# A change to a kernel

A Trainium2 kernel in raw Bass. Each change is traced through the code before it is run; then its result is given, and at the end why.

## The inputs

The reference program's inputs, by name, type and shape:

~~~text
L0_attn_x: float32 [4, 512, 128]
L0_attn_Wq: float32 [128, 128]
L0_attn_bq: float32 [128]
L0_attn_Wk: float32 [128, 128]
L0_attn_bk: float32 [128]
L0_attn_Wv: float32 [128, 128]
L0_attn_bv: float32 [128]
L0_ffn_W_enc: float32 [128, 256]
L0_ffn_b_enc: float32 [256]
L0_ffn_W_s2c: float32 [256, 64]
L0_ffn_b_s2c: float32 [64]
L0_ffn_Wr: float32 [64, 8]
L0_ffn_br: float32 [8]
L0_ffn_W1: float32 [8, 64, 128]
L0_ffn_b1: float32 [8, 128]
L0_ffn_W2: float32 [8, 128, 64]
L0_ffn_b2: float32 [8, 64]
L0_ffn_W_c2s: float32 [64, 256]
L0_ffn_b_c2s: float32 [256]
L0_ffn_W_dec: float32 [256, 128]
L0_ffn_b_dec: float32 [128]
L0_ffn_ln_g: float32 [128]
L0_ffn_ln_b: float32 [128]
~~~

## The kernel

This version passes the check below. Parts that the changes do not touch are left out, as marked.

~~~python
from contextlib import ExitStack
import concourse.bass as bass
from concourse import mybir
ALU = mybir.AluOpType
ACT = mybir.ActivationFunctionType
AX_X = mybir.AxisListType.X
F32 = mybir.dt.float32
BF16 = mybir.dt.bfloat16
# ... lines 9 to 15 stand in the diff
    W_enc, b_enc, W_s2c, b_s2c, Wr, br, W1, b1, W2, b2,
    W_c2s, b_c2s, W_dec, b_dec, ln_g, ln_b,
    out,
):
    B, S, D = x.shape
    H = W_enc.shape[1]
    M = W_s2c.shape[1]
    E = Wr.shape[1]
    EH = W1.shape[2]
    T = S // P
    TH = T // 2
    SH = S // 2
    HC = H // P
# ... lines 29 to 33 left out
    x_dram = x.rearrange("b (p t) d -> b p t d", t=T)
    out_dram = out.rearrange("b (p t) d -> b p t d", t=T)
    gates_dram = [nc.dram_tensor(f"gates{b}", [E, S], F32) for b in range(B)]
    with ExitStack() as ctx:
# ... lines 38 to 41 left out
        def sem(name):
            return ctx.enter_context(nc.semaphore(name))
        ident = sb("ident", [P, P])
        ones = sb("ones", [P, P])
        ones_bf = sb("ones_bf", [P, P], BF16)
# ... lines 47 to 50 left out
        w_qkv = sb("w_qkv", [P, 3, D])
        b_qk = sb("b_qk", [P, 2])
        bv_row = sb("bv_row", [1, D])
# ... lines 54 to 84 left out
        b_dec_stack = sb("b_dec_stack", [P, D], BF16)
        g_all = sb("g_all", [P, D])
        b_all = sb("b_all", [P, D])
        x_in = sb("x_in", [P, B, T, D])
        x_mid = sb("x_mid", [P, B, T, D])
        x_out = sb("x_out", [P, B, T, D])
# ... lines 91 to 122 left out
        z1 = sb("z1", [P, 2, T, D])
        z = sb("z", [P, 2, T, D])
        zn = sb("zn", [P, 2, T, D])
        LN_X, LN_ATT, LN_MID, LN_DEC, LN_Z = range(5)
        HALVES = [(0, TH), (TH, T)]
        def parts(n, b):
            if n in (LN_ATT, LN_MID):
# ... lines 130 to 135 stand in the diff
        stats = sb("stats", [P, 5, 2, T, 6])
        mean_var = sb("mean_var", [P, 5, 2, T, 2])
# ... lines 138 to 145 left out
        ps_t = psum("ps_t", [P, S])
        ps_a = psum("ps_a", [P, S])
        ps_o = psum("ps_o", [P, 2, S])
        ps_c = psum("ps_c", [P, 2, S])
        def xnT_halves(b):
            return [(ps_a, 0, S)] if b else [(ps_a, 0, SH), (ps_t, SH, S)]
# ... lines 152 to 159 left out
        def logit_banks(b):
            return ps_c if b == 0 else ps_o
        HIDDEN_BANKS = [(ps_s, ps_c, ps_s, ps_c), (ps_s, ps_c, ps_o, ps_s), (ps_o, ps_s, ps_o, ps_s)]
# ... lines 163 to 165 left out
        def spikes2_bank(b, h, c):
            return (ps_s if b == B - 1 and c else ps_c)[:, h, c * SH:(c + 1) * SH]
        def gates_bank(b):
# ... lines 169 to 180 stand in the diff
        d_s2c = sem("d_s2c")
        d_router = sem("d_router")
# ... lines 183 to 197 left out
        g_rstd = [sem(f"g_rstd{n}") for n in range(5)]
        g_mean = sem("g_mean")
        g_out = sem("g_out")
# ... lines 201 to 218 left out
        pe_h = sem("pe_h")
# ... lines 220 to 237 left out
        a_c2s = sem("a_c2s")
        a_dec_square = sem("a_dec_square")
        a_zn = sem("a_zn")
# ... lines 241 to 261 left out
        v_gate = sem("v_gate")
        v_gated = sem("v_gated")
# ... lines 264 to 277 stand in the diff
            for half in range(2):
                sp.dma_start(bias_rows[R_S2C:R_S2C + 1, half * M:(half + 1) * M], row(b_s2c)).then_inc(d_rows, 16)
            sp.dma_start(x_in[:, 1], x_dram[1]).then_inc(d_x[1][0], 16)
            sp.dma_start(w_s2c_raw[:, :, :], W_s2c.rearrange("(c p) m -> p c m", p=P)).then_inc(d_s2c, 16)
            sp.dma_start(w_enc[:, :], W_enc).then_inc(d_enc, 16)
            for half in range(2):
                sp.dma_start(w_r[half * M:(half + 1) * M], Wr).then_inc(d_router, 16)
            sp.dma_start(br_all[:, :], br.partition_broadcast(P)).then_inc(d_router, 16)
            sp.dma_start(w2[:, :, :], W2.rearrange("e h m -> h e m")).then_inc(d_w2, 16)
            sp.dma_start(b2_rows[:, :], b2).then_inc(d_w2, 16)
            sp.dma_start(w_dec_raw[:, :, :], W_dec.rearrange("(c p) d -> p c d", p=P)).then_inc(d_dec, 16)
            sp.dma_start(b_dec_row[:, :], row(b_dec)).then_inc(d_dec, 16)
            for half in range(2):
                sp.dma_start(w1[half * M:(half + 1) * M], W1.rearrange("e m h -> m e h")).then_inc(d_w1, 16)
            sp.dma_start(x_in[:, 2], x_dram[2]).then_inc(d_x[2][0], 16)
            for half in range(2):
                sp.dma_start(w_c2s[half * M:(half + 1) * M], W_c2s).then_inc(d_c2s, 16)
            sp.dma_start(g_all[:, :], ln_g.partition_broadcast(P)).then_inc(d_ln, 16)
            sp.dma_start(b_all[:, :], ln_b.partition_broadcast(P)).then_inc(d_ln, 16)
# ... lines 297 to 306 stand in the diff
                sp.dma_start(gates_dram[b].ap(), gateT[0:E, b % 2]).then_inc(d_gate_out, 16)
                sp.wait_ge(d_gate_out, 16 * (b + 1))
                if b >= 2:
                    sp.wait_ge(v_gated, E * (b - 1))
                for e in range(E):
                    sp.dma_start(gate_all[:, b % 2, e:e + 1],
# ... lines 313 to 319 left out
            sp.wait_ge(d_out, 16 * parts_done(LN_Z, B - 1, 1))
        @block.gpsimd
        def _(pool):
# ... lines 323 to 333 left out
            def inverse_std(n, b, i):
                t0, t1 = parts(n, b)[i]
                part = (slice(None), n, b % 2, slice(t0, t1))
                pool.wait_ge(v_veps[n], parts_done(n, b, i))
# ... lines 338 to 348 stand in the diff
                inverse_std(LN_X, 0, h)
            nc.gpsimd.memset(ones_bf[:, :], 1.0).then_inc(g_ones, 1)
            for h in range(2):
                inverse_std(LN_X, 1, h)
            pool.wait_ge(d_s2c, 16)
            nc.gpsimd.tensor_scalar(w_s2c[:, :, :], w_s2c_raw[:, :, :], 0.5, None, ALU.mult).then_inc(g_s2c, 1)
            nc.gpsimd.memset(b1_diag[:, :, :], 0.0).then_inc(g_zero_rows, 1)
            nc.gpsimd.memset(b_dec_stack[:, :], 0.0).then_inc(g_zero_rows, 1)
# ... lines 357 to 364 left out
            for h in range(2):
                inverse_std(LN_ATT, 1, h)
                inverse_std(LN_MID, 1, h)
            inverse_std(LN_X, 3, 0)
            for b in range(2):
                m = b + 2
                inverse_std(LN_ATT, m, 0)
                inverse_std(LN_MID, m, 0)
                if b >= 1:
# ... lines 374 to 396 stand in the diff
                act.wait_ge(pe_wa, 1)
                nc.scalar.activation(w_a[:, :], ps_c[:, 1, 0:D], ACT.Identity, scale=SCALE / P ** 2).then_inc(a_wa, 1)
            def xnT_out(b):
                for i, (bank, s0, s1) in enumerate(xnT_halves(b)):
# ... lines 401 to 403 left out
                    nc.scalar.activation(xnT[:, b % 2, s0:s1], bank[:, s0:s1], ACT.Identity,
                                         bias=ones[:, 0:1]).then_inc(a_xnT, 1)
            def y_out(b):
                for i, (bank, s0, s1) in enumerate(y_halves(b)):
                    act.wait_ge(pe_y, b + i + (b > 0) + 1)
                    nc.scalar.activation(yT[:, b % 2, s0:s1], bank[:, s0:s1], ACT.Identity).then_inc(a_y, 1)
# ... lines 410 to 413 left out
            def exps(b, t):
                act.wait_ge(v_max, T * b + t + 1)
                nc.scalar.activation(probs[:, b % 2, t], ps_s[:, t % 2], ACT.Exp, bias=neg_max[:, b % 2, t:t + 1],
                                     accum_out=prob_sum[:, b % 2, t:t + 1]).then_inc(a_exp, 1)
# ... lines 418 to 429 left out
            def spike(b, c):
                act.wait_ge(pe_enc, HC * b + c + 1)
                nc.scalar.activation(spikes[:, b % 2, c], enc_bank(b, c), ACT.Tanh,
                                     bias=bias_half[:, c:c + 1], scale=0.5).then_inc(a_enc, 1)
# ... lines 434 to 448 left out
            def moe_out(b):
                act.wait_ge(pe_moe, b + 1)
                nc.scalar.activation(moeT[:, b % 2], ps_t[:, 0:SH], ACT.Identity).then_inc(a_moe, 1)
            def spike2(b, c):
                act.wait_ge(pe_c2s, b + 1)
                nc.scalar.activation(spikes2[:, b % 2, c].rearrange("p (h s) -> p h s", h=2),
                                     ps_c[:, :, c * SH:(c + 1) * SH], ACT.Tanh,
                                     bias=bias_half[:, HC + c:HC + c + 1], scale=0.5).then_inc(a_c2s, 1)
            def spike2_last(h, c):
                b = B - 1
                act.wait_ge(pe_c2s, b + c + 1)
                nc.scalar.activation(spikes2[:, b % 2, c, h * SH:(h + 1) * SH], spikes2_bank(b, h, c),
                                     ACT.Tanh, bias=bias_half[:, HC + c:HC + c + 1], scale=0.5).then_inc(a_c2s, 1)
            def dec_square(b, i):
                if b == B - 1:
                    act.wait_ge(pe_dec, parts_done(LN_DEC, b, i))
                else:
                    act.wait_ge(v_z1, parts_done(LN_DEC, b, i))
                for t in range(*parts(LN_DEC, b)[i]):
# ... lines 468 to 489 stand in the diff
            xnT_out(0)
            y_out(0)
            exps(0, 0)
            exps(0, 1)
# ... lines 494 to 516 left out
            spike(0, 0)
            spike(0, 1)
            attn_squares(1, 1)
            xnT_out(2)
# ... lines 521 to 532 stand in the diff
                pT_out(m, 0)
                if b >= 1:
                    second_exp(b)
                exps(m, 2)
                pT_out(m, 1)
                gate_out(b)
                exps(m, 3)
# ... lines 540 to 546 left out
                if b >= 1:
                    dec_square(b - 1, 0)
# ... lines 549 to 551 left out
                hT_out(n)
                spike(n, 0)
# ... lines 554 to 603 stand in the diff
                    pe.wait_ge(a_y, 2)
                elif b == 2:
# ... lines 606 to 612 stand in the diff
                    mm.then_inc(pe_xnT, 1)
            def project_y(b):
                if b == 0:
                    pe.wait_ge(a_wa, 1)
                for i, (bank, s0, s1) in enumerate(y_halves(b)):
                    pe.wait_ge(a_xnT, b + i + (b > 0) + 1)
                    nc.tensor.matmul(bank[:, s0:s1], w_a[:, :], xnT[:, b % 2, s0:s1],
# ... lines 620 to 630 left out
            def scores(b, t):
                if b == 0 and t == 0:
                    pe.wait_ge(a_xnT, 2)
                if b == 0:
                    pe.wait_ge(a_y, t // TH + 1)
# ... lines 636 to 657 left out
            def attend(b, t):
                pe.wait_ge(a_pT, T * b + t + 1)
                if t == 0:
                    pe.wait_ge(a_v, b + 1)
                if b >= 1 and t % TH == 0:
                    pe.wait_ge(v_mid, T * (b - 1) + t + TH)
                if b == B - 1 and t == 0:
                    pe.wait_ge(v_logit, B - 2)
                for k in range(T):
                    mm = nc.tensor.matmul(attn_out(t), probsT[:, b % 2, t, k], v[:, b % 2, k],
                                          start=(k == 0), stop=(k == T - 1))
                if t % TH == TH - 1:
                    mm.then_inc(pe_o, 1)
# ... lines 671 to 702 left out
            def route(b):
                pe.wait_ge(a_cont, b + 1)
                if b == 0:
                    pe.wait_ge(d_router, 48)
                for u in range(TH):
                    for h in range(2):
                        half = slice(h * M, (h + 1) * M)
                        mm = nc.tensor.matmul(logit_banks(b)[:, h, u * E:(u + 1) * E],
                                              cont[half, b % 2, u * P:(u + 1) * P], w_r[half, :], start=True, stop=True)
# ... lines 712 to 717 stand in the diff
            def hidden_pair(b, p):
                if b == 0 and p == 0:
                    pe.wait_ge(d_w1, 32)
                if b < 2:
                    if p == 1:
                        pe.wait_ge(a_gT, b + 1)
                        if b == 1:
                            pe.wait_ge(v_z1, b)
                            pe.wait_ge(a_dec_square, T * b)
                    if p >= 2:
                        pe.wait_ge(v_gated, E * b + 2 * (p - 1))
                elif b == 2:
                    if p == 0:
# ... lines 731 to 737 stand in the diff
                    else:
                        pe.wait_ge(v_gated, E * b + 2)
                else:
                    pe.wait_ge(v_gated, (E * 2 + 6, E * 3, E * 3 + 2, E * 3 + 4)[p])
                for e in range(2 * p, 2 * p + 2):
                    for h in range(2):
                        half = slice(h * M, (h + 1) * M)
                        mm = nc.tensor.matmul(hidden_banks(b, e)[:, h], w1[half, e], cont[half, b % 2],
                                              start=True, stop=True)
                mm.then_inc(pe_h, 1)
            def expert_biases(b):
                pe.wait_ge(a_gT, b + 1)
                if b == 0:
                    pe.wait_ge(v_b2, 1)
# ... lines 752 to 757 stand in the diff
                    nc.tensor.matmul(ps_t[h * M:(h + 1) * M, 0:SH], b2_plus[:, :], gateT[:, b % 2, h * SH:(h + 1) * SH],
                                     start=True, stop=False)
            def expert_out(b, e):
                pe.wait_ge(v_gated, E * b + e + 1)
                for h in range(2):
                    mm = nc.tensor.matmul(ps_t[h * M:(h + 1) * M, 0:SH], w2[:, e], gated[:, e, h * SH:(h + 1) * SH],
# ... lines 764 to 766 left out
            def to_spikes(b):
                pe.wait_ge(a_moe, b + 1)
# ... lines 769 to 775 stand in the diff
                        half = slice(h * M, (h + 1) * M)
# ... lines 777 to 780 left out
            def decode(b, t):
                if b == 0 and t == 0:
# ... lines 783 to 798 stand in the diff
            project_v(0)
# ... lines 800 to 808 stand in the diff
            turn_probs(0, 2)
            attend(0, 1)
            pe.wait_ge(g_s2c, 1)
            for h in range(2):
                for c in range(HC):
                    mm = nc.tensor.matmul(ps_c[h * M:(h + 1) * M, 1, 0:1], w_s2c[:, c], ones[:, 0:1],
# ... lines 815 to 830 left out
            nc.tensor.matmul(ps_c[:, 0, 0:D], ones[0:1, :], b_dec_mid0[:, :], start=False, stop=True).then_inc(pe_bdec, 1)
# ... lines 832 to 853 left out
            for b in range(2):
# ... lines 855 to 858 left out
                if b >= 1:
                    decode(b - 1, 0)
                    decode(b - 1, 1)
                attend(m, 0)
# ... lines 863 to 881 stand in the diff
                expert_biases(b)
                expert_out(b, 0)
                expert_out(b, 1)
                hidden_pair(b, 2)
                expert_out(b, 2)
                expert_out(b, 3)
                hidden_pair(b, 3)
# ... lines 889 to 899 left out
                to_spikes(b)
# ... lines 901 to 916 stand in the diff
            hidden_pair(2, 3)
# ... lines 918 to 921 left out
            hidden_pair(3, 0)
# ... lines 923 to 938 left out
            for h in range(2):
                pe.wait_ge(a_c2s, HC * (B - 1) + HC * (h + 1))
# ... lines 941 to 943 left out
        def _(dve):
            def statistics(n, b, i, source):
                t0, t1 = parts(n, b)[i]
                part = slice(t0, t1)
                for t in range(t0, t1):
                    nc.vector.bn_stats(stats[:, n, b % 2, t], source(t)).then_inc(v_stats[n], 1)
                for t in range(t0, t1):
                    dve.wait_ge(v_stats[n], T * b + t + 1)
                    nc.vector.bn_aggr(mean_var[:, n, b % 2, t], stats[:, n, b % 2, t]).then_inc(v_mv[n], 1)
                dve.wait_ge(v_mv[n], T * b + t1)
                nc.vector.tensor_scalar(var_eps[:, n, b % 2, part], mean_var[:, n, b % 2, part, 1], EPS, None,
                                        ALU.add).then_inc(v_veps[n], 1)
            def normed(n, b, i, source, result, done):
                t0, t1 = parts(n, b)[i]
                dve.wait_ge(g_rstd[n], parts_done(n, b, i))
                for t in range(t0, t1):
                    nc.vector.tensor_scalar(result(t), source(t), mean_var[:, n, b % 2, t, 0:1], inv(n, b, t),
# ... lines 961 to 970 stand in the diff
            def row_max(b, t):
# ... lines 972 to 974 left out
            def attn_var(b, h):
                dve.wait_ge(a_exp, T * b + TH * (h + 1))
                part = slice(TH * h, TH * (h + 1))
                nc.vector.scalar_tensor_tensor(eps_term[:, b % 2, part], prob_sum[:, b % 2, part], EPS,
                                               prob_sum[:, b % 2, part], ALU.mult, ALU.mult).then_inc(v_epst, 1)
                dve.wait_ge(v_epst, 2 * b + h + 1)
                dve.wait_ge(a_square, T * b + TH * (h + 1))
                nc.vector.scalar_tensor_tensor(var_eps[:, LN_ATT, b % 2, part], square_sum[:, b % 2, part], 1.0 / D,
                                               eps_term[:, b % 2, part], ALU.mult,
                                               ALU.add).then_inc(v_veps[LN_ATT], 1)
            def mid_stats(b, h):
                dve.wait_ge(g_rstd[LN_ATT], parts_done(LN_ATT, b, h))
                for t in range(TH * h, TH * (h + 1)):
                    nc.vector.scalar_tensor_tensor(x_mid[:, b, t], attn_out(t), inv(LN_ATT, b, t), x_in[:, b, t],
                                                   ALU.mult, ALU.add).then_inc(v_mid, 1)
                dve.wait_ge(v_mid, T * b + TH * (h + 1))
# ... lines 991 to 993 left out
            def router_top(b):
                i = b % 2
                dve.wait_ge(pe_logit, b + 1)
                if b == 0:
                    dve.wait_ge(d_router, 48)
                nc.vector.tensor_tensor(logits[:, i].rearrange("p (r u) e -> p r u e", r=2),
                                        logit_banks(b)[:, :, 0:2 * E].rearrange("p r (u e) -> p r u e", u=2),
                                        br_all[:, :].unsqueeze(1).unsqueeze(1).to_broadcast([P, 2, 2, E]),
                                        ALU.add).then_inc(v_logit, 1)
                dve.wait_ge(v_logit, b + 1)
                for t in range(T):
                    nc.vector.max(top[:, i, t], logits[:, i, t]).then_inc(v_top, 1)
# ... lines 1006 to 1011 stand in the diff
                i = b % 2
                def wide(w):
                    return w[:, i].unsqueeze(2).to_broadcast([P, T, E])
                count = 9 * b
                if b == 0:
                    dve.wait_ge(g_const, 10)
                dve.wait_ge(v_topno, T * (b + 1))
                for pick, j in ((pick1, 0), (pick2, 1)):
                    nc.vector.tensor_tensor(pick[:, i], expert_no[:, :].unsqueeze(1).to_broadcast([P, T, E]),
                                            top_no[:, i, :, j:j + 1].to_broadcast([P, T, E]),
                                            ALU.is_equal).then_inc(v_gate, 1)
                dve.wait_ge(a_e2, b + 1)
                nc.vector.tensor_scalar(e_sum[:, i], e2[:, i], 1.0, None, ALU.add).then_inc(v_gate, 1)
                dve.wait_ge(v_gate, count + 3)
                nc.vector.reciprocal(w_first[:, i], e_sum[:, i]).then_inc(v_gate, 1)
                dve.wait_ge(v_gate, count + 4)
                nc.vector.tensor_tensor(w_second[:, i], e2[:, i], w_first[:, i], ALU.mult).then_inc(v_gate, 1)
                nc.vector.tensor_tensor(pick1[:, i], pick1[:, i], wide(w_first), ALU.mult).then_inc(v_gate, 1)
                dve.wait_ge(v_gate, count + 5)
                nc.vector.tensor_tensor(pick2[:, i], pick2[:, i], wide(w_second), ALU.mult).then_inc(v_gate, 1)
# ... lines 1032 to 1038 stand in the diff
                nc.vector.scalar_tensor_tensor(token_halves(gated[:, e]), hidden_banks(b, e), b1_minus[:, e:e + 1],
                                               token_halves(gate_all[:, b % 2, e]),
                                               ALU.max, ALU.mult).then_inc(v_gated, 1)
            def dec_scale(b, i):
                t0, t1 = parts(LN_DEC, b)[i]
                if b == B - 1:
                    dve.wait_ge(a_dec_square, T * b + t1)
                else:
# ... lines 1047 to 1054 stand in the diff
                t0, t1 = parts(LN_DEC, b)[i]
                dve.wait_ge(a_dec_square, T * b + t1)
# ... lines 1057 to 1065 stand in the diff
                dve.wait_ge(v_z, T * b + t1)
                statistics(LN_Z, b, i, lambda t: z[:, b % 2, t])
            def z_means(b, i):
# ... lines 1069 to 1082 stand in the diff
            dve.wait_ge(v_wv, 1)
# ... lines 1084 to 1092 stand in the diff
            dve.wait_ge(v_bias, 1)
            nc.vector.tensor_scalar(bias_half[:, 0:HC], bias_cols[:, R_ENC:R_ENC + HC], 0.5, None,
                                    ALU.mult).then_inc(v_bias2, 1)
            nc.vector.tensor_scalar(bias_half[:, HC:2 * HC], bias_cols[:, R_C2S:R_C2S + HC], 0.5, None,
                                    ALU.mult).then_inc(v_bias2, 1)
# ... lines 1098 to 1112 left out
            for c in range(HC):
                nc.vector.tensor_scalar(w_dec[:, c], w_dec_raw[:, c], dec_mean[:, c, 0:1], 0.5, ALU.subtract,
                                        ALU.mult).then_inc(v_wdec, 1)
            nc.vector.tensor_scalar(b_dec_mid0[:, :], b_dec_row[:, :], dec_mean[0:1, HC, 0:1], None,
                                    ALU.subtract).then_inc(v_wdec, 1)
# ... lines 1118 to 1133 left out
            nc.vector.tensor_copy(b_dec_sum[:, :], ps_c[:, 0, 0:D]).then_inc(v_bdec, 1)
            dve.wait_ge(pe_b2, 1)
            dve.wait_ge(g_zero_rows, 3)
            nc.vector.tensor_tensor(b2_plus[0:E, :], ps_c[0:E, 1, 0:M], b2_rows[:, :], ALU.add).then_inc(v_b2, 1)
# ... lines 1138 to 1142 left out
            nc.vector.tensor_tensor(b_dec_rest[:, :], b_dec_sum[:, :], b_dec_hi[:, :], ALU.subtract).then_inc(v_bdec, 1)
# ... lines 1144 to 1146 left out
            nc.vector.tensor_copy(b_dec_stack[0:1], b_dec_hi[0:1]).then_inc(v_bdec, 1)
            nc.vector.tensor_copy(b_dec_stack[32:33], b_dec_mid[32:33]).then_inc(v_bdec, 1)
            nc.vector.tensor_tensor(b_dec_stack[64:65], b_dec_rest[64:65], b_dec_mid[64:65], ALU.subtract).then_inc(
                v_bdec, 1)
            attn_var(1, 1)
            mid_norm(1, 0)
            mid_stats(1, 1)
# ... lines 1154 to 1159 stand in the diff
            x_stats(3)
            row_max(2, 3)
            x_norm(3)
            for b in range(2):
# ... lines 1164 to 1169 stand in the diff
                    dec_scale(b - 1, 0)
                attn_var(m, 0)
                mid_stats(m, 0)
                if b >= 1:
                    dec_var(b - 1, 0)
# ... lines 1175 to 1179 left out
                gate_hidden(b, 2)
                gate_hidden(b, 3)
                mid_norm(m, 1)
                for e in range(4, E):
                    gate_hidden(b, e)
                if m + 1 < B:
# ... lines 1186 to 1210 stand in the diff
            z_stats(B - 1, 0)
            z_means(B - 1, 0)
# ... lines 1213 to 1220 stand in the diff
        "L0_ffn_ln_g", "L0_ffn_ln_b"]
def kernel(**inputs):
# ... lines 1223 to 1237 left out
~~~

## The check

Each version is built for the chip and then run in the instruction-level simulator with its race detector on. The run must end, and the outputs must be finite and agree with the reference within bounds. A version can fail by a data race, a semaphore race, a deadlock, NaN or inf, wrong values, a read of memory that it has not written, or a refusal by the build. The simulator fills memory that was never written with NaN and refuses most reads of bytes that still belong to an earlier tile.

## Change 1, to the kernel above

~~~diff
--- before.py
+++ after.py
@@ -9,7 +9,7 @@
 U32 = mybir.dt.uint32
 P = 128
 EPS = 1e-5
-WARM_UP = 9
+WARM_UP = 7
 def attention_moe_block(
     nc: bass.Bass,
     x, Wq, bq, Wk, bk, Wv, bv,
@@ -130,6 +130,8 @@
                 return HALVES
             if n == LN_X:
                 return HALVES if b < 2 else [(0, T)]
+            if n == LN_DEC and b == 1:
+                return HALVES
             return HALVES if b == B - 1 else [(0, T)]
         def parts_done(n, b, i):
             return sum(len(parts(n, k)) for k in range(b)) + i + 1
@@ -169,12 +171,15 @@
             return ps_a if b == B - 1 else ps_c[:, 1]
         def token_halves(ap):
             return ap.rearrange("p (h s) -> p h s", h=2)
+        def decoded_bank(b, t):
+            if b == B - 1:
+                return ps_a if t >= TH else ps_t
+            return ps_t if b == 1 and t < TH else ps_c[:, 0]
         def decoded(b, t):
-            if b == B - 1 and t >= TH:
-                return ps_a[:, t * P:(t + 1) * P]
-            return (ps_t if b == B - 1 else ps_c[:, 0])[:, t * P:(t + 1) * P]
+            return decoded_bank(b, t)[:, t * P:(t + 1) * P]
         d_x = [[sem(f"d_x{b}{i}") for i in range(1 if b else 2)] for b in range(B)]
         d_qk = sem("d_qk")
+        d_qk_bias = sem("d_qk_bias")
         d_wv = sem("d_wv")
         d_rows = sem("d_rows")
         d_enc = sem("d_enc")
@@ -264,14 +269,18 @@
         v_z1 = sem("v_z1")
         v_z = sem("v_z")
         v_mean = sem("v_mean")
+        v_zn = sem("v_zn")
         v_out = sem("v_out")
         block = ctx.enter_context(nc.Block())
         @block.sync
         def _(sp):
             def row(vec, n=1):
                 return vec.rearrange("(a d) -> a d", a=n)
-            for i, (t0, t1) in enumerate(HALVES):
-                sp.dma_start(x_in[:, 0, t0:t1], x_dram[0, :, t0:t1]).then_inc(d_x[0][i], 16)
+            sp.dma_start(x_in[:, 0, 0:TH], x_dram[0, :, 0:TH]).then_inc(d_x[0][0], 16)
+            sp.dma_start(w_qkv[:, 0], Wq).then_inc(d_qk, 16)
+            sp.dma_start(x_in[:, 0, TH:T], x_dram[0, :, TH:T]).then_inc(d_x[0][1], 16)
+            sp.dma_start(w_qkv[:, 2], Wv).then_inc(d_wv, 16)
+            sp.dma_start(bv_row[:, :], row(bv)).then_inc(d_wv, 16)
             sp.dma_start(bias_rows[R_ENC:R_ENC + HC, :], row(b_enc, HC)).then_inc(d_rows, 16)
             sp.dma_start(bias_rows[R_C2S:R_C2S + HC, :], row(b_c2s, HC)).then_inc(d_rows, 16)
             sp.dma_start(bias_rows[R_B1:R_B1 + E, :], b1).then_inc(d_rows, 16)
@@ -297,10 +306,10 @@
             sp.dma_start(x_in[:, 3], x_dram[3]).then_inc(d_x[3][0], 16)
             def store(b, i):
                 t0, t1 = parts(LN_Z, b)[i]
-                if b < B - 1:
-                    sp.wait_ge(g_out, b + 1)
+                if b == 1:
+                    sp.wait_ge(g_out, 1)
                 else:
-                    sp.wait_ge(v_out, t1)
+                    sp.wait_ge(v_out, T * (b // 2) + t1 + (T if b == B - 1 else 0))
                 sp.dma_start(out_dram[b, :, t0:t1], x_out[:, b, t0:t1]).then_inc(d_out, 16)
             for b in range(B):
                 sp.wait_ge(a_gT, b + 1)
@@ -338,11 +347,11 @@
                 nc.gpsimd.tensor_tensor(rstd[part], var_eps[part], minus_half[:, t0:t1], ALU.pow).then_inc(g_rstd[n], 1)
             def minus_means(b):
                 pool.wait_ge(g_rstd[LN_Z], b + 1)
-                pool.wait_ge(v_mean, b + 1)
+                pool.wait_ge(v_mean, 1)
                 nc.gpsimd.tensor_tensor(mean_rstd[:, b % 2], minus_mean[:, b % 2], rstd[:, LN_Z, b % 2],
                                         ALU.mult).then_inc(g_mean, 1)
             def z_add(b):
-                pool.wait_ge(a_zn, T * (b + 1))
+                pool.wait_ge(a_zn, T)
                 nc.gpsimd.tensor_tensor(x_out[:, b], zn[:, b % 2], x_mid[:, b], ALU.add).then_inc(g_out, 1)
             pool.wait_ge(g_const, 1)
             for h in range(2):
@@ -374,23 +383,23 @@
                     inverse_std(LN_DEC, b - 1, 0)
                 inverse_std(LN_ATT, m, 1)
                 inverse_std(LN_MID, m, 1)
-            for b in range(3):
-                if b >= 1:
-                    inverse_std(LN_DEC, b, 0)
-                inverse_std(LN_Z, b, 0)
-                minus_means(b)
-                if b < 2:
-                    z_add(b)
+            inverse_std(LN_Z, 0, 0)
+            inverse_std(LN_DEC, 1, 0)
+            inverse_std(LN_DEC, 1, 1)
+            inverse_std(LN_Z, 1, 0)
+            minus_means(1)
+            z_add(1)
+            inverse_std(LN_DEC, 2, 0)
+            inverse_std(LN_Z, 2, 0)
             inverse_std(LN_DEC, B - 1, 0)
             inverse_std(LN_DEC, B - 1, 1)
-            z_add(2)
             inverse_std(LN_Z, B - 1, 0)
             inverse_std(LN_Z, B - 1, 1)
         @block.scalar
         def _(act):
             def w_out():
                 act.wait_ge(pe_wqk, 1)
-                act.wait_ge(d_qk, 64)
+                act.wait_ge(d_qk_bias, 32)
                 for i in range(2):
                     nc.scalar.activation(w_qkT[:, i], ps_c[:, 0, i * D:(i + 1) * D], ACT.Identity,
                                          bias=b_qk[:, i:i + 1], scale=float(P)).then_inc(a_wqk, 1)
@@ -468,22 +477,19 @@
                     nc.scalar.activation(dec_squares[:, b % 2, t], decoded(b, t), ACT.Square,
                                          accum_out=dec_square_sum[:, b % 2, t:t + 1]).then_inc(a_dec_square, 1)
             def z_norm(b):
-                act.wait_ge(g_mean, b + 1)
+                act.wait_ge(g_mean, 1)
                 act.wait_ge(g_rstd[LN_Z], b + 1)
                 for t in range(T):
                     nc.scalar.activation(zn[:, b % 2, t], z[:, b % 2, t], ACT.Identity, bias=mean_rstd[:, b % 2, t:t + 1],
                                          scale=rstd[:, LN_Z, b % 2, t:t + 1]).then_inc(a_zn, 1)
             def z_centre(h):
-                act.wait_ge(v_mean, B + h)
+                act.wait_ge(v_mean, h + 2)
                 for t in range(*HALVES[h]):
                     nc.scalar.activation(zn[:, (B - 1) % 2, t], z[:, (B - 1) % 2, t], ACT.Identity,
                                          bias=minus_mean[:, (B - 1) % 2, t:t + 1]).then_inc(a_zn, 1)
-            for i, weight in enumerate((Wq, Wk)):
-                act.dma_start(w_qkv[:, i], weight).then_inc(d_qk, 16)
             for i, bias in enumerate((bq, bk)):
-                act.dma_start(b_qk[:, i:i + 1], bias.rearrange("(d a) -> d a", a=1)).then_inc(d_qk, 16)
-            act.dma_start(w_qkv[:, 2], Wv).then_inc(d_wv, 16)
-            act.dma_start(bv_row[:, :], bv.rearrange("(a d) -> a d", a=1)).then_inc(d_wv, 16)
+                act.dma_start(b_qk[:, i:i + 1], bias.rearrange("(d a) -> d a", a=1)).then_inc(d_qk_bias, 16)
+            act.dma_start(w_qkv[:, 1], Wk).then_inc(d_qk, 16)
             act.wait_ge(g_warm, 1)
             nc.scalar.activation(warm[:, :], warm[:, :], ACT.Exp).then_inc(a_warm, 1)
             w_out()
@@ -521,12 +527,13 @@
             cont_out(0)
             y_out(2)
             second_exp(0)
+            exps(2, 0)
             values_out(2)
             for b in range(2):
                 n, m = b + 1, b + 2
                 more = m + 1 < B
-                exps(m, 0)
                 if b >= 1:
+                    exps(m, 0)
                     for c in range(HC):
                         spike2(b - 1, c)
                 exps(m, 1)
@@ -554,50 +561,51 @@
                 spike(n, 1)
                 moe_out(b)
                 cont_out(n)
-            for c in range(HC):
-                spike2(1, c)
+            spike2(1, 0)
             hT_out(3)
             second_exp(2)
-            z_norm(0)
+            spike2(1, 1)
+            spike(3, 0)
+            spike(3, 1)
             gate_out(2)
             dec_square(1, 0)
-            spike(3, 0)
-            spike(3, 1)
             cont_out(3)
+            dec_square(1, 1)
             second_exp(3)
             gate_out(3)
-            z_norm(1)
             moe_out(2)
             for c in range(HC):
                 spike2(2, c)
+            z_norm(1)
             dec_square(2, 0)
             moe_out(3)
             for h in range(2):
                 for c in range(HC):
                     spike2_last(h, c)
-            z_norm(2)
             for h in range(2):
                 dec_square(B - 1, h)
             for h in range(2):
                 z_centre(h)
         @block.tensor
         def _(pe):
-            def fold_weights():
+            def fold_qk():
                 pe.wait_ge(g_centre, 2)
-                pe.wait_ge(d_qk, 64)
+                pe.wait_ge(d_qk, 32)
                 for i in range(2):
                     mm = nc.tensor.matmul(ps_c[:, 0, i * D:(i + 1) * D], w_qkv[:, i], centre[:, :],
                                           start=True, stop=True)
                 mm.then_inc(pe_wqk, 1)
+            def fold_v():
                 pe.wait_ge(d_wv, 32)
                 nc.tensor.matmul(ps_s[:, 1, 0:D], centre[:, :], w_qkv[:, 2], start=True, stop=False)
                 nc.tensor.matmul(ps_s[:, 1, 0:D], inv_row[:, :], bv_row[:, :], start=False, stop=True).then_inc(pe_wv, 1)
+            def fold_a():
                 pe.wait_ge(a_wqk, 2)
                 nc.tensor.matmul(ps_c[:, 1, 0:D], w_qkT[:, 0], w_qkT[:, 1], start=True, stop=True).then_inc(pe_wa, 1)
             def warm_up(count):
                 for _ in range(count):
                     nc.tensor.matmul(ps_t[:, :], zeros[:, 0:P], zeros[:, :], start=True, stop=True)
-            def turn_x(b):
+            def turn_x(b, i=0):
                 if b == 0:
                     pe.wait_ge(g_const, 2)
                 elif b == 1:
@@ -606,7 +614,7 @@
                     pe.wait_ge(a_hT, 1)
                 else:
                     pe.wait_ge(a_v, 3)
-                for bank, s0, s1 in xnT_halves(b):
+                for bank, s0, s1 in xnT_halves(b)[i:i + 1]:
                     for t in range(s0 // P, s1 // P):
                         pe.wait_ge(v_xn, T * b + t + 1)
                         mm = nc.tensor.transpose(bank[:, t * P:(t + 1) * P], xn[:, b % 2, t], ident[:, :])
@@ -712,6 +720,8 @@
                 mm.then_inc(pe_logit, 1)
             def turn_gates(b):
                 pe.wait_ge(v_gate, 9 * (b + 1))
+                if b == 2:
+                    pe.wait_ge(a_c2s, HC * b)
                 for t in range(T):
                     mm = nc.tensor.transpose(gates_bank(b)[0:E, t * P:(t + 1) * P], gate[:, b % 2, t], ident[:, :])
                 mm.then_inc(pe_gT, 1)
@@ -731,7 +741,7 @@
                         pe.wait_ge(v_gated, E + 6)
                     elif p == 1:
                         pe.wait_ge(a_gT, b + 1)
-                        pe.wait_ge(v_z1, b)
+                        pe.wait_ge(v_z1, parts_done(LN_DEC, 1, 1))
                         pe.wait_ge(a_dec_square, T * b)
                     elif p == 2:
                         pe.wait_ge(v_logit, B)
@@ -752,6 +762,9 @@
                     pe.wait_ge(d_w2, 32)
                 if b + 2 < B:
                     pe.wait_ge(a_pT, T * (b + 3))
+                elif b == 2:
+                    pe.wait_ge(v_z1, parts_done(LN_DEC, 1, 0))
+                    pe.wait_ge(a_dec_square, T + TH)
                 else:
                     pe.wait_ge(a_moe, b)
                 for h in range(2):
@@ -769,7 +782,7 @@
                 if b == 0:
                     pe.wait_ge(d_c2s, 32)
                 if b == B - 1:
-                    pe.wait_ge(v_z1, b)
+                    pe.wait_ge(v_z1, parts_done(LN_DEC, b - 1, 0))
                     pe.wait_ge(a_dec_square, T * b)
                 for c in range(HC):
                     for h in range(2):
@@ -783,16 +796,24 @@
                     pe.wait_ge(v_bdec, 7)
                 if b < B - 1 and t == 0:
                     pe.wait_ge(a_c2s, HC * (b + 1))
-                nc.tensor.matmul(decoded(b, t), ones_bf[:, :], b_dec_stack[:, :], start=True, stop=False)
+                last = any(t == t1 - 1 for _, t1 in parts(LN_DEC, b))
+                for t0, t1 in parts(LN_DEC, b):
+                    if t == t0:
+                        nc.tensor.matmul(decoded_bank(b, t)[:, t0 * P:t1 * P].rearrange("p (t d) -> p t d", d=D),
+                                         ones_bf[:, :], b_dec_stack[:, :].unsqueeze(1).to_broadcast([P, t1 - t0, D]),
+                                         start=True, stop=False)
                 for c in range(HC):
                     mm = nc.tensor.matmul(decoded(b, t), spikes2[:, b % 2, c, t * P:(t + 1) * P], w_dec[:, c],
-                                          start=False, stop=(c == HC - 1))
-                if any(t == t1 - 1 for _, t1 in parts(LN_DEC, b)):
+                                          start=False, stop=(last and c == HC - 1))
+                if last:
                     mm.then_inc(pe_dec, 1)
             pe.wait_ge(v_zeros, 1)
             warm_up(WARM_UP)
-            fold_weights()
-            turn_x(0)
+            fold_qk()
+            fold_a()
+            turn_x(0, 0)
+            fold_v()
+            turn_x(0, 1)
             project_y(0)
             scores(0, 0)
             scores(0, 1)
@@ -800,9 +821,9 @@
             pe.wait_ge(d_rows, 16 * 5)
             nc.tensor.transpose(ps_c[:, 0, 0:ROWS], bias_rows[:, :], ident[0:ROWS, 0:ROWS]).then_inc(pe_bias, 1)
             turn_probs(0, 0)
-            turn_x(1)
             scores(0, 2)
             turn_probs(0, 1)
+            turn_x(1)
             attend(0, 0)
             project_y(1)
             scores(0, 3)
@@ -863,19 +884,22 @@
                 turn_probs(m, 1)
                 turn_gates(b)
                 scores(m, 3)
-                if b >= 1:
-                    decode(b - 1, 2)
-                    decode(b - 1, 3)
                 attend(m, 1)
                 turn_probs(m, 2)
                 if more:
                     turn_x(m + 1)
+                if b >= 1:
+                    decode(b - 1, 2)
+                    decode(b - 1, 3)
                 attend(m, 2)
                 turn_probs(m, 3)
                 if more:
                     project_y(m + 1)
-                attend(m, 3)
-                hidden_pair(b, 0)
+                    attend(m, 3)
+                    hidden_pair(b, 0)
+                else:
+                    hidden_pair(b, 0)
+                    attend(m, 3)
                 hidden_pair(b, 1)
                 if more:
                     project_v(m + 1)
@@ -901,16 +925,18 @@
                 route(n)
             turn_h(3)
             hidden_pair(2, 0)
-            for t in range(T):
-                decode(1, t)
-            turn_gates(2)
             encode(3, 0)
             encode(3, 1)
+            turn_gates(2)
+            decode(1, 0)
+            decode(1, 1)
             to_cont(3)
+            decode(1, 2)
+            decode(1, 3)
+            route(3)
+            hidden_pair(2, 2)
             hidden_pair(2, 1)
-            route(3)
             expert_biases(2)
-            hidden_pair(2, 2)
             turn_gates(3)
             expert_out(2, 0)
             expert_out(2, 1)
@@ -961,10 +987,9 @@
                                             ALU.subtract, ALU.mult).then_inc(done, 1)
             def inv(n, b, t):
                 return rstd[:, n, b % 2, t:t + 1]
-            def x_stats(b):
-                for i in range(len(parts(LN_X, b))):
-                    dve.wait_ge(d_x[b][0 if b else i], 16)
-                    statistics(LN_X, b, i, lambda t: x_in[:, b, t])
+            def x_stats(b, i=0):
+                dve.wait_ge(d_x[b][0 if b else i], 16)
+                statistics(LN_X, b, i, lambda t: x_in[:, b, t])
             def x_norm(b):
                 for i in range(len(parts(LN_X, b))):
                     normed(LN_X, b, i, lambda t: x_in[:, b, t], lambda t: xn[:, b % 2, t], v_xn)
@@ -1006,6 +1031,8 @@
                 dve.wait_ge(v_top, T * (b + 1))
                 nc.vector.tensor_tensor(top_diff[:, i], top[:, i, :, 1], top[:, i, :, 0],
                                         ALU.subtract).then_inc(v_diff, 1)
+            def router_index(b):
+                i = b % 2
                 for t in range(T):
                     nc.vector.max_index(top_no[:, i, t], top[:, i, t], logits[:, i, t]).then_inc(v_topno, 1)
             def router_gates(b):
@@ -1032,7 +1059,8 @@
                 dve.wait_ge(v_gate, count + 7)
                 nc.vector.tensor_tensor(gate[:, i], pick1[:, i], pick2[:, i], ALU.add).then_inc(v_gate, 2)
             def gate_hidden(b, e):
-                dve.wait_ge(pe_h, E // 2 * b + e // 2 + 1)
+                pair = (0, 2, 1, 3)[e // 2] if b == 2 else e // 2
+                dve.wait_ge(pe_h, E // 2 * b + pair + 1)
                 dve.wait_ge(d_gate_in[b % 2][e], 16 * (b // 2 + 1))
                 if e == 0 and b >= 1:
                     dve.wait_ge(pe_moe, b)
@@ -1047,8 +1075,8 @@
                     dve.wait_ge(pe_dec, parts_done(LN_DEC, b, i))
                 if b == 0:
                     dve.wait_ge(d_ln, 32)
-                bank = (ps_a if b == B - 1 and i else ps_t)[:, :] if b == B - 1 else ps_c[:, 0]
-                nc.vector.tensor_tensor(z1[:, b % 2, t0:t1], bank[:, t0 * P:t1 * P].rearrange("p (t d) -> p t d", d=D),
+                nc.vector.tensor_tensor(z1[:, b % 2, t0:t1],
+                                        decoded_bank(b, t0)[:, t0 * P:t1 * P].rearrange("p (t d) -> p t d", d=D),
                                         g_all[:, :].unsqueeze(1).to_broadcast([P, t1 - t0, D]),
                                         ALU.mult).then_inc(v_z1, 1)
             def dec_var(b, i):
@@ -1057,9 +1085,10 @@
                 nc.vector.tensor_scalar(var_eps[:, LN_DEC, b % 2, t0:t1], dec_square_sum[:, b % 2, t0:t1], 1.0 / D, EPS,
                                         ALU.mult, ALU.add).then_inc(v_veps[LN_DEC], 1)
             def z_stats(b, i):
-                dve.wait_ge(g_rstd[LN_DEC], parts_done(LN_DEC, b, i))
-                dve.wait_ge(v_z1, parts_done(LN_DEC, b, i))
                 t0, t1 = parts(LN_Z, b)[i]
+                decoded_part = [end for _, end in parts(LN_DEC, b)].index(t1)
+                dve.wait_ge(g_rstd[LN_DEC], parts_done(LN_DEC, b, decoded_part))
+                dve.wait_ge(v_z1, parts_done(LN_DEC, b, decoded_part))
                 for t in range(t0, t1):
                     nc.vector.scalar_tensor_tensor(z[:, b % 2, t], z1[:, b % 2, t], inv(LN_DEC, b, t), b_all[:, :],
                                                    ALU.mult, ALU.add).then_inc(v_z, 1)
@@ -1069,14 +1098,22 @@
                 t0, t1 = parts(LN_Z, b)[i]
                 nc.vector.tensor_scalar(minus_mean[:, b % 2, t0:t1], mean_var[:, LN_Z, b % 2, t0:t1, 0], -1.0, None,
                                         ALU.mult).then_inc(v_mean, 1)
-            def z_add(i):
-                dve.wait_ge(g_rstd[LN_Z], parts_done(LN_Z, B - 1, i))
-                for t in range(*parts(LN_Z, B - 1)[i]):
-                    dve.wait_ge(a_zn, T * (B - 1) + t + 1)
-                    nc.vector.scalar_tensor_tensor(x_out[:, B - 1, t], zn[:, (B - 1) % 2, t], inv(LN_Z, B - 1, t),
-                                                   x_mid[:, B - 1, t], ALU.mult, ALU.add).then_inc(v_out, 1)
+            def z_centre(b):
+                for t in range(T):
+                    nc.vector.tensor_scalar(zn[:, b % 2, t], z[:, b % 2, t], mean_var[:, LN_Z, b % 2, t, 0:1], None,
+                                            ALU.subtract).then_inc(v_zn, 1)
+            def z_add(b, i):
+                dve.wait_ge(g_rstd[LN_Z], parts_done(LN_Z, b, i))
+                for t in range(*parts(LN_Z, b)[i]):
+                    if b < B - 1:
+                        dve.wait_ge(v_zn, T * (b // 2) + t + 1)
+                    else:
+                        dve.wait_ge(a_zn, T + t + 1)
+                    nc.vector.scalar_tensor_tensor(x_out[:, b, t], zn[:, b % 2, t], inv(LN_Z, b, t),
+                                                   x_mid[:, b, t], ALU.mult, ALU.add).then_inc(v_out, 1)
             nc.vector.memset(zeros[:, :], 0.0).then_inc(v_zeros, 1)
-            x_stats(0)
+            x_stats(0, 0)
+            x_stats(0, 1)
             x_norm(0)
             dve.wait_ge(pe_wv, 1)
             nc.vector.bn_stats(wv_stats[:, :], ps_s[:, 1, 0:D]).then_inc(v_wv, 1)
@@ -1084,9 +1121,10 @@
             nc.vector.bn_aggr(wv_mean[:, :], wv_stats[:, :]).then_inc(v_wv, 1)
             dve.wait_ge(v_wv, 2)
             nc.vector.tensor_scalar(wv[:, :], ps_s[:, 1, 0:D], wv_mean[:, 0:1], None, ALU.subtract).then_inc(v_wv, 1)
-            x_stats(1)
+            x_stats(1, 0)
             row_max(0, 0)
             row_max(0, 1)
+            x_stats(1, 1)
             x_norm(1)
             dve.wait_ge(pe_bias, 1)
             nc.vector.tensor_copy(bias_cols[:, :], ps_c[:, 0, 0:ROWS]).then_inc(v_bias, 1)
@@ -1154,6 +1192,7 @@
             router_top(0)
             row_max(2, 0)
             row_max(2, 1)
+            router_index(0)
             router_gates(0)
             mid_norm(1, 1)
             row_max(2, 2)
@@ -1164,6 +1203,7 @@
                 m = b + 2
                 if b >= 1:
                     router_top(b)
+                    router_index(b)
                     row_max(m, 2)
                     router_gates(b)
                     row_max(m, 3)
@@ -1186,25 +1226,35 @@
                     row_max(m + 1, 0)
                     row_max(m + 1, 1)
             z_stats(0, 0)
-            z_means(0, 0)
             router_top(2)
+            router_index(2)
             router_gates(2)
+            z_centre(0)
+            z_add(0, 0)
             dec_scale(1, 0)
+            dec_scale(1, 1)
+            router_top(3)
+            router_index(3)
+            router_gates(3)
+            for e in range(4):
+                gate_hidden(2, e)
             dec_var(1, 0)
+            dec_var(1, 1)
+            for e in range(4, E):
+                gate_hidden(2, e)
             z_stats(1, 0)
             z_means(1, 0)
-            router_top(3)
-            router_gates(3)
-            for e in range(E):
-                gate_hidden(2, e)
-            gate_hidden(3, 0)
-            gate_hidden(3, 1)
+            for e in range(4):
+                gate_hidden(3, e)
             dec_scale(2, 0)
-            for e in range(2, E):
-                gate_hidden(3, e)
+            gate_hidden(3, 4)
+            gate_hidden(3, 5)
             dec_var(2, 0)
+            gate_hidden(3, 6)
+            gate_hidden(3, 7)
             z_stats(2, 0)
-            z_means(2, 0)
+            z_centre(2)
+            z_add(2, 0)
             dec_var(B - 1, 0)
             dec_scale(B - 1, 0)
             dec_var(B - 1, 1)
@@ -1213,8 +1263,8 @@
             dec_scale(B - 1, 1)
             z_stats(B - 1, 1)
             z_means(B - 1, 1)
-            z_add(0)
-            z_add(1)
+            z_add(B - 1, 0)
+            z_add(B - 1, 1)
 _INS = ["L0_attn_x", "L0_attn_Wq", "L0_attn_bq", "L0_attn_Wk", "L0_attn_bk", "L0_attn_Wv", "L0_attn_bv",
         "L0_ffn_W_enc", "L0_ffn_b_enc", "L0_ffn_W_s2c", "L0_ffn_b_s2c", "L0_ffn_Wr", "L0_ffn_br", "L0_ffn_W1",
         "L0_ffn_b1", "L0_ffn_W2", "L0_ffn_b2", "L0_ffn_W_c2s", "L0_ffn_b_c2s", "L0_ffn_W_dec", "L0_ffn_b_dec",
~~~

### Trace

1. The diff, in order.
 - `WARM_UP` 9 to 7 (`ps_t`).
 - `parts(LN_DEC, 1)` becomes HALVES. `decoded_bank` puts block 1, t<2, in `ps_t`.
 - New semaphores `d_qk_bias`, `v_zn`; Wq, Wv, bv move to the sync queue.
 - `store` waits; Pool LN_Z tail; ACT `w_out`, `z_norm`, `z_centre`, `exps(2, 0)` and tail order.
 - PE: fold split, `turn_x(b, i)`, waits in `turn_gates`, `hidden_pair`, `expert_biases`, `to_spikes`; `decode` with one bias matmul per part; order of start-up, loop and tail.
 - DVE: `x_stats(b, i)`, `router_index`, pair map in `gate_hidden`, `dec_scale` bank, `z_stats`, `z_centre`, `z_add`, new tail.

2. Weights. Wq and Wk each add 16 to `d_qk`; `fold_qk` waits 32, the full total. The two biases give `d_qk_bias` 32, which `w_out` awaits. Wv and bv give `d_wv` 32, which `fold_v` awaits. Does `fold_a` before `turn_x(0, 0)` lock? It needs `a_wqk` 2, which needs only `pe_wqk` and the biases. No cycle. `ps_c[:, 0]` and `ps_c[:, 1]` are distinct banks.

3. `turn_x`. Block 0 has two banks, taken by i=0 and i=1; later blocks have one entry, so `[0:1]` covers it. `pe_xnT` counts are unchanged. `x_stats(1, 0)` and `(1, 1)` both use `d_x[1][0]`; blocks 2 and 3 have one part. Later, `turn_x(1)` follows `turn_probs(0, 1)`; the ACT order of `pT_out(0, 0)` against `xnT_out(1)` is left out, so that order is not settled here.

4. Bias in `decode`. The first t of a part runs one `start=True` matmul over t1-t0 tiles: 512 columns for block 0, 256 for the others' halves. The moving operand is a repeated `b_dec_stack`, at most 512 wide, inside one bank. Later matmuls have `start=False`. The Trainium skill's PSUM page says `first_mm` clears the whole bank's bits on the written quadrants, so could another start in that bank fall between t=0 and t=3? For block 0, between `decode(0, 1)` and `decode(0, 2)` stand attend, turn_probs, `turn_gates(1)` and scores. Gates go to `ps_c[:, 1]`, scores to `ps_s`; `expert_biases` waiting on `a_pT` fits turn_probs in `ps_t`. Block 1: t=0,1 are adjacent in `ps_t`, t=2,3 adjacent in `ps_c[:, 0]`. No printed start intervenes, and a cleared bit would be needed for a loss.

5. LN_DEC counts. Parts are 1, 2, 1, 2, so `parts_done` gives 1; 2, 3; 4; 5, 6. PE waits: `hidden_pair(2, 1)` uses 3, `expert_biases(2)` uses 2 with `a_dec_square` 6, `to_spikes(3)` uses 4 with 12. `hidden_pair(1, 1)` keeps 1 for block 0. `z_stats(1, 0)` finds end 4 at index 1 and waits for 3; `z_stats(3, 0)` waits for 5. All agree.

6. Is `ps_t` free for `decode(1, 0)`? It waits `a_c2s` 4; ACT runs `moe_out(1)` before `spike2(1, 0)`, and ACT is FIFO, so that read is done. `enc_bank(3, c)` is left out; if it were `ps_t`, nothing printed would hold `decode(1, 0)` behind `spike(3, c)`. No printed line places it there. Then `expert_biases(2)` waits for the DVE read (`v_z1` 2) and the ACT reads (6).

7. Reordered hidden pairs. PE issues pairs 0, 2, 1, 3 for block 2: `pe_h` 9, 10, 11, 12. The map `(0, 2, 1, 3)` makes e=2,3 wait 8+2+1=11 and e=4,5 wait 10. Pair 2's wait on `v_logit` 4 follows `route(3)`. Pair 1 needs `a_gT` 3 and both decode halves read. Pair 3 waits `v_gated` 18. Correct.

8. Loop, block 1: does `hidden_pair(1, 0)`, now before `attend(3, 3)`, overwrite `ps_s` under `exps(3, 3)`? Pair 0 has no wait of its own. `turn_probs(3, 3)` stands before it and transposes the output of `exps(3, 3)`; its wait is left out, but that operand requires it. The DVE row maximum precedes that exp through `v_max`. Closed as far as printed.

9. `decode(0, 2..3)` now comes after `turn_probs(3, 2)`. DVE reaches `dec_scale(0, 0)` after `row_max(3, 3)`, and `scores(3, 3)` is already issued. `attend(3, 2)` needs only block 2's `v_mid`. No cycle appears.

10. Tail order. ACT `second_exp(2)` needs `router_top(2)`, which DVE does before any `dec_scale(1)`. `spike2(1, 1)` gives `a_c2s` 4; `turn_gates(2)` also awaits it, covering `ps_c[:, 1]`. `gate_out(2)`, then decode half 0, `dec_scale(1, 0)`, `dec_square(1, 0)`, `cont_out(3)` after `to_cont(3)`. `dec_scale(1, 1)` needs `decode(1, 3)`, which does not depend on that ACT read in the printed code. `router_top(3)` follows `route(3)`. `turn_gates(3)` and `gate_hidden(2, 0)` follow without a loop.

11. LN_Z. `v_mean` goes 1 (block 1), 2, 3; waits are 1 and h+2. `a_zn`: 4 from `z_norm(1)`, then 5 to 8; DVE waits T+t+1. `v_zn`: 4 then 8 against T*(b//2)+t+1. `v_out`: 4, 8, then 10 and 12, as `store` expects. `g_out` has one increment and wait 1.

12. Reuse by parity. Can `z_stats(3, 0)` overwrite `z[:, 1]` while `z_norm(1)` reads? It waits `g_rstd[LN_DEC]` 5, behind Pool's `z_add(1)`, which waits `a_zn` 4. The same chain protects `zn[:, 1]`: ACT's centring waits on `v_mean` after it. `var_eps[LN_Z, 0]` is rewritten only after `z_add(0, 0)` awaited `g_rstd[LN_Z]` 1. `z_centre(0)` reads means after the `v_mv` wait in `statistics`. `dec_square_sum` parity 1 is rewritten only after `to_spikes(3)` awaited `v_z1` 4, behind `dec_var(1, 1)` on DVE.

13. Weighing. No printed line fails. The riskiest new access is `decode(1, 0)` into `ps_t`, closed for the previous MoE read by `pe.wait_ge(a_c2s, HC * (b + 1))`; the unseen encoder bank and start-up ACT order remain a small doubt. The forecast is that the version passes.

Verdict before the run: it passes the check (chance of passing: 77 in 100).

### Result

The version passed the check. It also gave the right result on a Trainium2 chip.

## Why change 1 passed

A near version failed with a data race:

~~~text
PsumBankConflict: PSUM bank conflict (core 0): DVE READ(ps_c) and the earlier PE WRITE(ps_c) both use PSUM bank 6, partitions 0-31, and nothing orders them: the earlier instruction is PE instruction #383 and engine DVE is only synchronized with PE instructions through #380.
Prior Instruction I-1078 :  PE Matmult out=[dt.float32@ps_c_set+256:[[1024, 128], [1, 256]]] in=[dt.float32@cont_set:[[512, 64], [1, 256]], dt.float32@w1_set+384:[[1024, 64], [1, 128]]] start_tensor_calc=True stop_tensor_calc=True tile_size=(64, 128) tile_position=(0, 0) 
[cut]
~~~

From that version to this one:

~~~diff
--- before.py
+++ after.py
@@ -1060,5 +1060,6 @@
                 nc.vector.tensor_tensor(gate[:, i], pick1[:, i], pick2[:, i], ALU.add).then_inc(v_gate, 2)
             def gate_hidden(b, e):
-                dve.wait_ge(pe_h, E // 2 * b + e // 2 + 1)
+                pair = (0, 2, 1, 3)[e // 2] if b == 2 else e // 2
+                dve.wait_ge(pe_h, E // 2 * b + pair + 1)
                 dve.wait_ge(d_gate_in[b % 2][e], 16 * (b // 2 + 1))
                 if e == 0 and b >= 1:
@@ -1085,7 +1086,8 @@
                                         ALU.mult, ALU.add).then_inc(v_veps[LN_DEC], 1)
             def z_stats(b, i):
-                dve.wait_ge(g_rstd[LN_DEC], parts_done(LN_DEC, b, i))
-                dve.wait_ge(v_z1, parts_done(LN_DEC, b, i))
                 t0, t1 = parts(LN_Z, b)[i]
+                decoded_part = [end for _, end in parts(LN_DEC, b)].index(t1)
+                dve.wait_ge(g_rstd[LN_DEC], parts_done(LN_DEC, b, decoded_part))
+                dve.wait_ge(v_z1, parts_done(LN_DEC, b, decoded_part))
                 for t in range(t0, t1):
                     nc.vector.scalar_tensor_tensor(z[:, b % 2, t], z1[:, b % 2, t], inv(LN_DEC, b, t), b_all[:, :],
~~~

The easiest place to break is the new issue order of block 2's hidden pairs. PE now issues `hidden_pair(2, 2)` before `hidden_pair(2, 1)`, and each ends with `mm.then_inc(pe_h, 1)`. With E = 8, block 2 takes `pe_h` through 9, 10, 11, 12 for pairs 0, 2, 1, 3. The semaphore counts pairs and does not name them.

`pair = (0, 2, 1, 3)[e // 2] if b == 2 else e // 2` makes experts 2 and 3 wait for 11, and experts 4 and 5 for 10.

The near version kept `e // 2`, so experts 2 and 3 waited for 10, which pair 2 supplies. The message names a PE matmul of `w1_set+384`, expert 3, writing `ps_c`, as #383, while DVE is synchronized only through #380. A pair has four matmuls, so #380 fits the end of pair 2 and #383 fits expert 3 with h = 0. The DVE reader is not named; likely it is `gate_hidden(2, 2)`, the first reader of what pair 1 writes to that bank.

The deciding rule is in the code: a count wait on the increments of one engine's compute instructions covers them in issue order. The Trainium skill's PSUM page adds that a PE write and a VectorE read on one bank and quadrant collide.

The near version's `z_stats` lines also differ, but its message does not concern them; that fault alone was not run.

The trace in hindsight. The forecast was right. Step 7 decided it, with `pe_h` 9, 10, 11, 12 and waits of 11 and 10.

Step 4 is false in "256 for the others' halves": block 2 has one part of 512 columns. Step 9 is false in "needs only block 2's `v_mid`": `attend(3, 2)` also waits for `a_pT` 15. Step 2 is too narrow in "needs only `pe_wqk` and the biases": ACT also passes `act.wait_ge(g_warm, 1)` before `w_out()`, which adds no printed cycle.

Steps 3, 4, 6, 8 and 10 leaned on left-out lines: the ACT start-up order, the bank of turn_probs, `enc_bank`, the wait in `turn_probs` and the inputs of `second_exp`. The simulator pass settles that none of these fails its check; the chip result was right as well.

To carry over. When producers that share one counting semaphore are issued in a new order, recompute for each consumer which count its own producer now reaches.
